# A change to a kernel

A Trainium2 kernel in Tile for eight cores. Each change is traced through the code before it is run; then its result is given, and at the end why.

## The inputs

From the reference program:

~~~python
kernel_name = 'mk_sandwich_d1_jaxref_r4_2120cc'
_drawn_inputs = setup_float32
def setup_float32(seed: int=0):
    np.random.seed(seed)
    _w = jnp.asarray
    def _L0_attn_setup():
        import jax, jax.numpy as jnp
        import numpy as np
        DIM = 512
        HIDDEN = 1024
        BATCH = 4
        SEQ = 512
        key = jax.random.key(0)
        ks = jax.random.split(key, 4)
        scale_in = 1.0 / np.sqrt(DIM)
        scale_out = 1.0 / np.sqrt(HIDDEN)
        return {'x': jax.random.normal(ks[0], (BATCH, SEQ, DIM), dtype=jnp.float32), 'W_in': jax.random.normal(ks[1], (HIDDEN, DIM), dtype=jnp.float32) * scale_in, 'b_in': jnp.zeros((HIDDEN,), dtype=jnp.float32), 'W_out': jax.random.normal(ks[2], (DIM, HIDDEN), dtype=jnp.float32) * scale_out, 'b_out': jnp.zeros((DIM,), dtype=jnp.float32), 'gamma': jnp.ones((HIDDEN,), dtype=jnp.float32), 'beta': jnp.zeros((HIDDEN,), dtype=jnp.float32)}
    _L0_attn_in = _L0_attn_setup()
    def _L0_ffn_setup():
        import jax, jax.numpy as jnp
        import numpy as np
        B, S, H, I = (1, 64, 512, 1536)
        def _quantized_matmul(x, w, scale):
            wq = w.astype(jnp.float8_e4m3fn).astype(x.dtype)
            y = jnp.einsum('bsi,io->bso', x, wq)
            return y * scale
        key = jax.random.key(0)
        ks = jax.random.split(key, 7)
        return {'x': jax.random.normal(ks[0], (B, S, H), dtype=jnp.float32), 'gate_w': jax.random.normal(ks[1], (H, I), dtype=jnp.float32) * 0.02, 'up_w': jax.random.normal(ks[2], (H, I), dtype=jnp.float32) * 0.02, 'down_w': jax.random.normal(ks[3], (I, H), dtype=jnp.float32) * 0.02, 'gate_scale': jax.random.uniform(ks[4], (I,), dtype=jnp.float32, minval=0.5, maxval=1.5), 'up_scale': jax.random.uniform(ks[5], (I,), dtype=jnp.float32, minval=0.5, maxval=1.5), 'down_scale': jax.random.uniform(ks[6], (H,), dtype=jnp.float32, minval=0.5, maxval=1.5)}
    _L0_ffn_in = _L0_ffn_setup()
    _d = {'L0_attn_x': _L0_attn_in['x'], 'L0_attn_W_in': _L0_attn_in['W_in'], 'L0_attn_b_in': _L0_attn_in['b_in'], 'L0_attn_W_out': _L0_attn_in['W_out'], 'L0_attn_b_out': _L0_attn_in['b_out'], 'L0_attn_gamma': _L0_attn_in['gamma'], 'L0_attn_beta': _L0_attn_in['beta'], 'L0_ffn_gate_w': _L0_ffn_in['gate_w'], 'L0_ffn_up_w': _L0_ffn_in['up_w'], 'L0_ffn_down_w': _L0_ffn_in['down_w'], 'L0_ffn_gate_scale': _L0_ffn_in['gate_scale'], 'L0_ffn_up_scale': _L0_ffn_in['up_scale'], 'L0_ffn_down_scale': _L0_ffn_in['down_scale']}
    _x0 = _d['L0_attn_x']
    _d['L0_attn_x'] = jax.random.normal(jax.random.fold_in(jax.random.key(0), 1), (2, 1024, 512), dtype=_x0.dtype)
    del _x0
    return _d
def setup_float32(seed=0):
    import zlib
    import numpy as np
    out = dict(_drawn_inputs(seed))
    spreads = {'L0_attn_b_in': (0.0, 0.1),
     'L0_attn_b_out': (0.0, 0.1),
     'L0_attn_gamma': (1.0, 0.2),
     'L0_attn_beta': (0.0, 0.1)}
    factors = {}
    for name, (base, spread) in spreads.items():
        noise = np.random.default_rng([zlib.crc32(name.encode()), seed]).standard_normal(out[name].shape)
        drawn = base * np.exp(spread * noise) if base else spread * noise
        out[name] = jnp.asarray(drawn.astype(out[name].dtype))
    for name, factor in factors.items():
        out[name] = (out[name] * factor).astype(out[name].dtype)
    return out
def setup_inputs():
    return {k: jnp.asarray(v).astype(jnp.bfloat16) for k, v in setup_float32(0).items()}
~~~

## The kernel

This version passes the check below.

~~~python
import numpy as np
import concourse.bass as bass
from concourse import mybir
from concourse.kernels.custom_comms.operand import get_peer_info
from concourse.libnrt import PhysicalAddress, logical_to_physical_core_id
from concourse.masks import make_identity
BF = mybir.dt.bfloat16
F32 = mybir.dt.float32
I32 = mybir.dt.int32
U16 = mybir.dt.uint16
ACT = mybir.ActivationFunctionType
OP = mybir.AluOpType
L = 8
H = L // 2
WARM = 64
TOK = 256
HALO = WARM + L
HC = HALO // L
T = HALO + TOK
C = TOK // L
CC = C + 1
TC = HC + C
NS = 4
EPS = 1e-5
NQ = 1536
WORDER = (("d", 0), ("g", 0), ("g", 1), ("d", 1), ("g", 2), ("g", 3), ("d", 2), ("u", 0), ("u", 1), ("d", 3), ("u", 2), ("u", 3))
def input_shard_spec():
    return {}
def kernel(tc, ins, outs):
    nc = tc.nc
    x, out = ins["L0_attn_x"], outs[0]
    xf = x[:, :, :].rearrange("b s d -> (b s) d")
    w_in, w_out = ins["L0_attn_W_in"], ins["L0_attn_W_out"]
    pid_sp = nc.sync.partition_id()
    mask_np = np.ones((8, 128), np.float32)
    mask_np[0] = 0.0
    mask_np[4] = 0.0
    mask_dram = nc.inline_tensor(mask_np)
    with tc.tile_pool(name="const", bufs=1) as cp, tc.tile_pool(name="work", bufs=2) as wp, \
            tc.tile_pool(name="psz", bufs=6, space=bass.MemoryType.PSUM) as ppz, \
            tc.tile_pool(name="psb", bufs=2, space=bass.MemoryType.PSUM) as ppb, \
            tc.manual_schedule():
        def psz(shape, dt, nm):
            return ppz.tile(shape, dt, name=nm, tag="z")
        def psb(shape, dt, nm):
            return ppb.tile(shape, dt, name=nm, tag="b")
        win = [cp.tile([128, 2, 512], BF, name=f"win{i}") for i in range(4)]
        w_in_v = w_in[:, :].rearrange("(g p) d -> p g d", p=128)
        xt = [cp.tile([128, 512], BF, name=f"xt{i}") for i in range(2)]
        xh = cp.tile([HALO, 512], BF, name="xh")
        def half_rows(v, h):
            return v.rearrange("(c h e) d -> h c e d", h=2, e=H)[h]
        for i in range(2):
            nc.scalar.dma_start(out=win[i][:], in_=w_in_v[:, 2 * i:2 * i + 2, :])
        nc.sync.dma_start(out=xt[0][:], in_=half_rows(xf[bass.ds(pid_sp * TOK, TOK), :], 0))
        nc.sync.dma_start(out=xt[1][:], in_=half_rows(xf[bass.ds(pid_sp * TOK, TOK), :], 1))
        hoff = (pid_sp * TOK + (2048 - HALO)) % 2048
        nc.sync.dma_start(out=xh[:], in_=xf[bass.ds(hoff, HALO), :])
        for i in range(2, 4):
            nc.sync.dma_start(out=win[i][:], in_=w_in_v[:, 2 * i:2 * i + 2, :])
        mask = cp.tile([128, 1], F32, name="mask")
        nc.sync.dma_start(out=mask[:], in_=mask_dram[bass.ds(pid_sp, 1), :].rearrange("o p -> p o"))
        wout = cp.tile([128, 4, 1024], BF, name="wout")
        for i in range(2):
            nc.sync.dma_start(out=wout[:, 2 * i:2 * i + 2, :],
                              in_=w_out[256 * i:256 * i + 256, :].rearrange("(k p) h -> p k h", p=128))
        bout = cp.tile([1, 512], BF, name="bout")
        nc.sync.dma_start(out=bout[:], in_=ins["L0_attn_b_out"][:].rearrange("(o d) -> o d", o=1))
        gw = ins["L0_ffn_gate_w"][:, :].rearrange("(k p) i -> p k i", p=128)
        uw = ins["L0_ffn_up_w"][:, :].rearrange("(k p) i -> p k i", p=128)
        dw = ins["L0_ffn_down_w"][:, :].rearrange("(k p) h -> p k h", p=128)
        raw = {}
        dsc = cp.tile([128, 512], BF, name="dsc")
        for nm, k in WORDER:
            t = cp.tile([128, NQ], BF, name=f"raw{nm}{k}")
            if nm == "d":
                nc.sync.dma_start(out=t[:].rearrange("p (a h) -> p a h", a=3), in_=dw[:, 3 * k:3 * k + 3, :])
            else:
                nc.sync.dma_start(out=t[:], in_=(gw if nm == "g" else uw)[:, k, :])
            raw[nm, k] = t
        nc.sync.dma_start(out=dsc[:], in_=ins["L0_ffn_down_scale"][:].rearrange("(o d) -> o d", o=1).broadcast_to([128, 512]))
        ident = cp.tile([128, 128], BF, name="ident")
        make_identity(nc, ident[:])
        vec = cp.tile([48, 128], BF, name="vec")
        for nm, r0, n in (("L0_attn_gamma", 0, 8), ("L0_attn_b_in", 8, 8), ("L0_attn_beta", 16, 8),
                          ("L0_ffn_gate_scale", 24, 12), ("L0_ffn_up_scale", 36, 12)):
            nc.gpsimd.dma_start(out=vec[r0:r0 + n, :], in_=ins[nm][:].rearrange("(g p) -> g p", p=128))
        zero = cp.tile([128, 512], BF, name="zero")
        nc.vector.memset(zero[:], 0.0)
        stall = cp.tile([128, 9, 9], F32, name="stall")
        nc.vector.memset(stall[:], 0.0)
        nc.vector.memset(stall[:, :, 8:9], 512 * EPS)
        mvall = cp.tile([128, 9, 2], F32, name="mvall")
        rsall = cp.tile([128, 9], F32, name="rsall")
        mhalf = cp.tile([128, 1], F32, name="mhalf")
        nc.vector.memset(mhalf[:], -0.5)
        ones = cp.tile([1, 128], BF, name="ones")
        nc.vector.memset(ones[:], 1.0)
        onec = cp.tile([128, 1], BF, name="onec")
        nc.vector.memset(onec[:], 1.0)
        init = cp.tile([128, 2, CC], BF, name="init")
        nc.gpsimd.memset(init[:], 0.0)
        def spin(n, cols=512):
            wu = psz([128, 512], F32, "wu")
            for _ in range(n):
                nc.tensor.matmul(wu[:, :cols], lhsT=zero[:, :128], rhs=zero[:, :cols], start=True, stop=True)
        def stats(src, parts, n):
            nc.vector.bn_stats(out=stall[:parts, n, 0:6], in_=src)
            nc.vector.bn_aggr(out=mvall[:parts, n, :], in_=stall[:parts, n, :])
            nc.gpsimd.tensor_tensor(out=rsall[:parts, n:n + 1], in0=mvall[:parts, n, 1:2], in1=mhalf[:parts, :], op=OP.pow)
        def center(out, src, parts, n):
            nc.vector.tensor_scalar(out=out, in0=src, scalar1=mvall[:parts, n, 0:1], scalar2=rsall[:parts, n:n + 1],
                                    op0=OP.subtract, op1=OP.mult)
        winT = cp.tile([128, 8, 4, 128], BF, name="winT")
        def win_t(g, eng, ps=psb):
            pt = ps([128, 4, 128], BF, "pt")
            for k in range(4):
                nc.tensor.transpose(pt[:, k, :], win[g // 2][:, g % 2, k * 128:(k + 1) * 128], ident[:])
            (nc.vector.tensor_copy if eng is nc.vector else nc.scalar.copy)(winT[:, g, :, :], pt[:])
        xT = cp.tile([128, 4, T], BF, name="xT")
        xTm = xT[:, :, HALO:].rearrange("p k (c h e) -> p k h c e", h=2, e=H)
        def x_t(n, eng):
            parts = srcs[n][1]
            pt = psb([128, 4, 128], BF, "ptx")
            for k in range(4):
                nc.tensor.transpose(pt[:, k, :parts], xns[n][:parts, k * 128:(k + 1) * 128], ident[:parts, :parts])
            copy = nc.vector.tensor_copy if eng is nc.vector else nc.scalar.copy
            if n < 2:
                copy(xTm[:, :, n, :, :], pt[:].rearrange("p k (c e) -> p k c e", e=H))
            else:
                copy(xT[:, :, :HALO], pt[:, :, :HALO])
        srcs = ((xt[0], 128), (xt[1], 128), (xh, HALO))
        xns = [wp.tile([128, 512], BF, name=f"xn{n}") for n in range(3)]
        def bn(n):
            src, parts = srcs[n]
            nc.vector.bn_stats(out=stall[:parts, n, 0:6], in_=src[:, :])
        def agg(n):
            parts = srcs[n][1]
            nc.vector.bn_aggr(out=mvall[:parts, n, :], in_=stall[:parts, n, :])
            nc.gpsimd.tensor_tensor(out=rsall[:parts, n:n + 1], in0=mvall[:parts, n, 1:2], in1=mhalf[:parts, :], op=OP.pow)
        def norm(n):
            src, parts = srcs[n]
            center(xns[n][:parts, :], src[:, :], parts, n)
        spin(5)
        win_t(0, nc.scalar)
        win_t(1, nc.scalar)
        win_t(2, nc.scalar)
        win_t(3, nc.scalar)
        bn(0)
        agg(0)
        bn(2)
        agg(2)
        norm(0)
        bn(1)
        agg(1)
        norm(2)
        norm(1)
        spin(4)
        pv = psb([128, 48], BF, "pv")
        nc.tensor.transpose(pv[:], vec[:], ident[:48, :48])
        vT = cp.tile([128, 48], F32, name="vT")
        nc.vector.tensor_copy(vT[:], pv[:])
        x_t(0, nc.scalar)
        win_t(4, nc.scalar, psz)
        win_t(5, nc.scalar, psz)
        bias = cp.tile([128, 8], F32, name="bias")
        nc.vector.tensor_add(bias[:], vT[:, 8:16], vT[:, 16:24])
        for j in range(2):
            nc.gpsimd.tensor_scalar(out=init[:, j, 0:1], in0=mask[:], scalar1=-1.0, scalar2=1.0, op0=OP.mult, op1=OP.mult)
            nc.gpsimd.tensor_copy(init[:, j, 1:2], mask[:])
        diag = [cp.tile([128, 2, 128], BF, name=f"diag{i}") for i in range(NS)]
        for g in range(8):
            nc.gpsimd.tensor_scalar(out=diag[g // 2][:, g % 2, :], in0=ident[:], scalar1=vT[:, g:g + 1],
                                    scalar2=1.0, op0=OP.mult, op1=OP.mult)
        U = [cp.tile([128, 2, T], BF, name=f"U{i}") for i in range(NS)]
        Uv = [u[:].rearrange("p g (c e) -> p g c e", e=L) for u in U]
        pus = {}
        def u_mm(gs, n):
            for g in gs:
                if g not in pus:
                    pus[g] = psz([128, T], F32, "pu")
                pu, u = pus[g], U[g // 2]
                out = pu[:, HALO:].rearrange("p (c h e) -> p h c e", h=2, e=H)[:, n] if n < 2 else pu[:, :HALO]
                rhs = (lambda k: xTm[:, k, n, :, :]) if n < 2 else (lambda k: xT[:, k, :HALO])
                for k in range(4):
                    nc.tensor.matmul(out, lhsT=winT[:, g, k, :], rhs=rhs(k), start=(k == 0), stop=(k == 3), skip_group_check=True)
                if n == 2:
                    nc.vector.tensor_scalar(out=u[:, g % 2, :HALO], in0=pu[:, :HALO], scalar1=bias[:, g:g + 1], scalar2=mask[:, 0:1],
                                            op0=OP.add, op1=OP.mult)
                elif n == 1:
                    if g % 2:
                        nc.vector.tensor_scalar(out=u[:, g % 2, HALO:], in0=pu[:, HALO:], scalar1=bias[:, g:g + 1], scalar2=None, op0=OP.add)
                    else:
                        nc.scalar.activation(u[:, g % 2, HALO:], pu[:, HALO:], ACT.Identity, bias=bias[:, g:g + 1])
        u_mm((0, 1), 0)
        x_t(2, nc.vector)
        u_mm((2, 3), 0)
        x_t(1, nc.vector)
        u_mm(range(4), 2)
        win_t(6, nc.scalar)
        win_t(7, nc.scalar)
        u_mm(range(4), 1)
        u_mm(range(4, 8), 2)
        u_mm(range(4, 8), 0)
        u_mm(range(4, 8), 1)
        xc = [cp.tile([128, 512], F32, name=f"xc{h}") for h in range(2)]
        vx1 = cp.tile([128, 2], F32, name="vx1")
        nc.gpsimd.tensor_scalar(out=vx1[:], in0=mvall[:, 0:2, 1], scalar1=1.0, scalar2=1.0, op0=OP.add, op1=OP.mult)
        for h in range(2):
            nc.gpsimd.tensor_scalar(out=xc[h][:], in0=xt[h][:], scalar1=mvall[:, h, 0:1], scalar2=2.0 / 512, op0=OP.subtract, op1=OP.mult)
        woT = cp.tile([128, 8, 512], BF, name="woT")
        wot = {}
        def wout_t(g, half):
            if half == 0:
                wot[g] = psb([128, 4, 128], BF, "pto")
            for k in range(2 * half, 2 * half + 2):
                nc.tensor.transpose(wot[g][:, k, :], wout[:, k, g * 128:(g + 1) * 128], ident[:])
            if half:
                nc.vector.tensor_copy(woT[:, g, :], wot[g][:].rearrange("p a b -> p (a b)"))
        def quant(nm, k):
            r = raw[nm, k]
            tag = "d" if nm == "d" else "w"
            m = wp.tile([128, NQ], BF, name="qm" + tag)
            tt = wp.tile([128, NQ], BF, name="qt" + tag)
            yield lambda: nc.vector.tensor_scalar(out=m[:].bitcast(U16), in0=r[:].bitcast(U16), scalar1=0x7F80, scalar2=None, op0=OP.bitwise_and)
            yield lambda: nc.vector.tensor_scalar(out=m[:], in0=m[:], scalar1=2.0 ** -6, scalar2=24.0, op0=OP.max, op1=OP.mult)
            if nm == "d":
                nc.gpsimd.tensor_add(tt[:], r[:], m[:])
                nc.gpsimd.tensor_sub(r[:], tt[:], m[:])
            else:
                yield lambda: nc.vector.tensor_add(tt[:], r[:], m[:])
                yield lambda: nc.vector.tensor_sub(r[:], tt[:], m[:])
        def scale_down(k):
            v = raw["d", k][:].rearrange("p (a h) -> p a h", a=3)
            nc.vector.tensor_tensor(out=v, in0=v, in1=dsc[:].unsqueeze(1).broadcast_to([128, 3, 512]), op=OP.mult)
        def dve_work():
            for nm, k in WORDER:
                yield from quant(nm, k)
            for k in range(4):
                yield lambda k=k: scale_down(k)
        st0 = [cp.tile([128, 2, CC], BF, name=f"st{i}") for i in range(NS)]
        S = [[cp.tile([128, 2, CC, H], BF, name=f"S{h}_{i}") for i in range(NS)] for h in range(2)]
        AHEAD = 2
        def run(steps, after=None):
            zs = {}
            def prefill(n):
                if n < len(steps):
                    i, c0, cols, e, _, _ = steps[n]
                    zs[n] = psz([128, 2, CC], F32, "z")
                    nc.tensor.matmul(zs[n][:, :, :cols], lhsT=ident[:], rhs=Uv[i][:, :, c0:c0 + cols, e], start=True, stop=False,
                                     skip_group_check=True)
            for n in range(AHEAD):
                prefill(n)
            for n, (i, c0, cols, e, src, dst) in enumerate(steps):
                z = zs.pop(n)
                for j in range(2):
                    nc.tensor.matmul(z[:, j, :cols], lhsT=diag[i][:, j, :], rhs=src(j), start=False, stop=True, skip_group_check=True)
                nc.scalar.activation(dst, z[:, :, :cols], ACT.Tanh)
                prefill(n + AHEAD)
                if after:
                    after(n)
        def main_pass(lo, first):
            steps = []
            for t in range(L):
                h, e = divmod(t, H)
                for i in range(NS):
                    if e:
                        src = (lambda j, i=i, h=h, e=e: S[h][i][:, j, lo:, e - 1])
                    elif h:
                        src = (lambda j, i=i: S[0][i][:, j, lo:, H - 1])
                    else:
                        src = (lambda j, i=i: first(i, j))
                    steps.append((i, WARM // L + lo, CC - lo, t, src, S[h][i][:, :, lo:, e]))
            return steps
        pys = [None, None]
        def y_part(h, g):
            if g < 0:
                nc.tensor.matmul(pys[h][:], lhsT=ones[:], rhs=bout[:], start=True, stop=False)
            else:
                nc.tensor.matmul(pys[h][:], lhsT=S[h][g // 2][:, g % 2, 1:, :], rhs=woT[:, g, :], start=False, stop=(g == 7))
        steps = []
        cur = [init for _ in range(NS)]
        for k in range(WARM):
            for i in range(NS):
                nt = st0[i] if k == WARM - 1 else wp.tile([128, 2, CC], BF, name=f"s{i}")
                steps.append((i, k // L, CC, k % L, (lambda j, t=cur[i]: t[:, j, :]), nt[:]))
                cur[i] = nt
        steps += main_pass(0, lambda i, j: st0[i][:, j, :])
        recv = [nc.dram_tensor(f"recv{h}", [8, 128, 512], BF) for h in range(2)]
        work = dve_work()
        def filler(n):
            k, i = divmod(n, NS)
            if i == NS - 1:
                if 2 <= k < 18:
                    wout_t((k - 2) // 2, k % 2)
                if k >= 18 or k % 2 == 0:
                    op = next(work, None)
                    if op:
                        op()
            if k >= WARM + H:
                m = n - (WARM + H) * NS
                if m == 0:
                    pys[0] = psb([128, 512], F32, "py")
                if m < 9:
                    y_part(0, m - 1)
        run(steps, filler)
        for op in work:
            op()
        flag = cp.tile([1, 4], I32, name="flag")
        def differ(c0):
            D = cp.tile([128, NS, 2, C], BF, name="D")
            for i in range(NS):
                nc.vector.tensor_tensor(out=D[:, i, :, c0:], in0=st0[i][:, :, 1 + c0:], in1=S[1][i][:, :, c0:C, H - 1], op=OP.not_equal)
            return D
        def any_differ(D, c0):
            pf = psz([1, 2, C], F32, "pf")
            for i in range(NS):
                nc.tensor.matmul(pf[:, :, c0:], lhsT=onec[:], rhs=D[:, i, :, c0:], start=(i == 0), stop=(i == NS - 1))
            nc.vector.tensor_reduce(out=flag[:, 0:1], in_=pf[:, :, c0:], op=OP.max, axis=mybir.AxisListType.XY)
            return pf
        warm = cp.tile([128, 1], F32, name="warm")
        nc.scalar.activation(warm[:], mhalf[:], ACT.Silu)
        pys[1] = psb([128, 512], F32, "py")
        for g in range(-1, 8):
            y_part(1, g)
        res = [cp.tile([128, 512], BF, name=f"res{h}") for h in range(2)]
        x1 = [cp.tile([128, 512], F32, name=f"x1{i}") for i in range(2)]
        f = [cp.tile([128, 12, 128], BF, name=f"f{h}") for h in range(2)]
        hT = [[cp.tile([128, 2, 128], BF, name=f"hT{h}_{a}") for a in range(2)] for h in range(2)]
        cov = cp.tile([128, 2], F32, name="cov")
        v2 = cp.tile([128, 2], F32, name="v2")
        mr = cp.tile([128, 2], F32, name="mr")
        m2 = cp.tile([128, 2], F32, name="m2")
        r2 = cp.tile([128, 2], F32, name="r2")
        def mid(h):
            n = 3 + h
            one = slice(h, h + 1)
            r, my = rsall[:, n:n + 1], mvall[:, n, 0:1]
            nc.vector.bn_stats(out=stall[:, n, 0:6], in_=pys[h][:])
            nc.vector.bn_aggr(out=mvall[:, n, :], in_=stall[:, n, :])
            nc.gpsimd.tensor_tensor(out=r, in0=mvall[:, n, 1:2], in1=mhalf[:], op=OP.pow)
            yield
            junk = wp.tile([128, 512], BF, name="junk")
            nc.vector.tensor_tensor_reduce(out=junk[:], in0=pys[h][:], in1=xc[h][:], scale=1.0, scalar=0.0, op0=OP.mult, op1=OP.add,
                                           accum_out=cov[:, one])
            yield
            nc.vector.scalar_tensor_tensor(out=v2[:, one], in0=r, scalar=-EPS, in1=cov[:, one], op0=OP.mult, op1=OP.add)
            nc.vector.tensor_scalar(out=v2[:, one], in0=v2[:, one], scalar1=r, scalar2=vx1[:, one], op0=OP.mult, op1=OP.add)
            nc.gpsimd.tensor_tensor(out=r2[:, one], in0=v2[:, one], in1=mhalf[:], op=OP.pow)
            nc.gpsimd.tensor_tensor(out=mr[:, one], in0=my, in1=r, op=OP.mult)
            nc.vector.scalar_tensor_tensor(out=x1[h][:], in0=pys[h][:], scalar=r, in1=xt[h][:], op0=OP.mult, op1=OP.add)
            nc.vector.tensor_scalar(out=m2[:, one], in0=my, scalar1=r, scalar2=mvall[:, h, 0:1], op0=OP.mult, op1=OP.add)
            yield
            hn = [wp.tile([128, 256], BF, name=f"hn{a}") for a in range(2)]
            for a in range(2):
                nc.vector.tensor_scalar(out=hn[a][:], in0=x1[h][:, 256 * a:256 * a + 256], scalar1=m2[:, one], scalar2=r2[:, one],
                                        op0=OP.subtract, op1=OP.mult)
            yield
            for a in range(2):
                pt = psz([128, 2, 128], BF, "pth")
                for k in range(2):
                    nc.tensor.transpose(pt[:, k, :], hn[a][:, k * 128:(k + 1) * 128], ident[:])
                (nc.vector.tensor_copy if a and h else nc.scalar.copy)(hT[h][a][:], pt[:])
        def shift(h):
            nc.gpsimd.tensor_scalar(out=x1[h][:], in0=x1[h][:], scalar1=mr[:, h:h + 1], scalar2=1.0, op0=OP.subtract, op1=OP.mult)
        spin(3)
        first, other = mid(0), mid(1)
        for _ in range(4):
            next(first)
        next(other)
        next(first, None)
        next(other)
        D = differ(0)
        def gate_up(h, j):
            pgu = psz([128, 2, 128], F32, "pgu")
            for a, nm in enumerate(("g", "u")):
                for k in range(4):
                    nc.tensor.matmul(pgu[:, a, :], lhsT=raw[nm, k][:, j * 128:(j + 1) * 128], rhs=hT[h][k // 2][:, k % 2, :],
                                     start=(k == 0), stop=(k == 3))
            sg = wp.tile([128, 128], BF, name="sg")
            nc.scalar.activation(sg[:], pgu[:, 0, :], ACT.Silu, scale=vT[:, 24 + j:25 + j])
            nc.vector.scalar_tensor_tensor(out=f[h][:, j, :], in0=pgu[:, 1, :], scalar=vT[:, 36 + j:37 + j], in1=sg[:],
                                           op0=OP.mult, op1=OP.mult)
        def down(h):
            pd = psb([128, 512], F32, "pd")
            for k in range(12):
                nc.tensor.matmul(pd[:], lhsT=f[h][:, k, :], rhs=raw["d", k // 3][:, (k % 3) * 512:(k % 3 + 1) * 512],
                                 start=(k == 0), stop=(k == 11))
            return pd
        def tail(h, pd):
            stats(pd[:], 128, 7 + h)
            y = wp.tile([128, 512], F32, name="y2")
            for a in (slice(0, 256), slice(256, 512)):
                center(y[:, a], pd[:, a], 128, 7 + h)
            for a in (slice(0, 256), slice(256, 512)):
                nc.vector.tensor_add(res[h][:, a], y[:, a], x1[h][:, a])
        of = out[:, :, :].rearrange("b s d -> (b s) d").rearrange("(r c h e) d -> h c e r d", r=8, h=2, e=H)
        ob = out[:, :, :].rearrange("b s d -> (b s) d").rearrange("(c h e) d -> h c (e d)", h=2, e=H)
        def gather(cc, h):
            engines = [mybir.EngineType.Pool, mybir.EngineType.SP] + ([mybir.EngineType.Activation] if h else [])
            for arm in tc.SwitchCoreId(engines):
                rank = arm.logical % 8
                pa = [PhysicalAddress.from_phys(logical_to_physical_core_id(arm.logical - rank + r, arm.node_id_4), node_id=arm.node_id_4)
                      for r in range(8)]
                if rank:
                    to = get_peer_info(arm.pa, pa[0])
                    cc.remote_dma(recv[h][rank], res[h][:], remote_sem=cc.sems[h], pid=to.peer_pid,
                                  routing_id=to.peer_routing_id, dma_engine_mask=to.peer_dma_mask)
                else:
                    cc.wait_entry_barrier(synchronizes=[recv[h][:]])
                    n = sum(bin(get_peer_info(pa[r], pa[0]).peer_dma_mask).count("1") for r in range(1, 8))
                    cc.wait_inc(cc.sems[h], n, acquire=[recv[h][:]])
                    nc.sync.dma_start(out=of[h, :, :, 0, :], in_=res[h][:])
                    for a, b in ((1, 4), (4, 8)):
                        (nc.scalar if h and a == 1 else nc.sync).dma_start(out=ob[h, a * C:b * C, :], in_=recv[h][a:b].rearrange("r (c e) d -> (r c) (e d)", e=H))
        with tc.collective(replica_groups=[list(range(8))], shared_outs=[recv[0][:], recv[1][:]], sems=2) as cc:
            for j in range(12):
                gate_up(0, j)
                if j in (0, 1, 4):
                    next(other, None)
                if j == 2:
                    any_differ(D, 0)
            shift(0)
            shift(1)
            for j in range(2):
                gate_up(1, j)
            pd = down(0)
            for j in range(2, 6):
                gate_up(1, j)
            tail(0, pd)
            gather(cc, 0)
            for j in range(6, 12):
                gate_up(1, j)
            pd = down(1)
            tail(1, pd)
            gather(cc, 1)
~~~

## The check

Each version is built for the chip and then run in the instruction-level simulator with its race detector on. The run must end, and the outputs must be finite and agree with the reference within bounds. A version can fail by a data race, a semaphore race, a deadlock, NaN or inf, wrong values, a read of memory that it has not written, or a refusal by the build. The simulator fills memory that was never written with NaN and refuses most reads of bytes that still belong to an earlier tile. Tile gives a tile its slot at its first write; tiles of one tag take their slots in the order in which the code first writes them, while other ready work may be reordered; a deadlock over slots is found when the kernel is built. The race detector takes semaphore waits and drains, with what follows from them, as order. Queue order serves between TensorE's matmuls and transposes, except in the row-tile case below; on another engine it does not order a compute instruction's write after an earlier compute instruction's read, whatever the distance. It also counts as data races, when nothing orders them, two engines on one PSUM bank and 32-partition quadrant, reads included; two matmuls from different row tiles of one tiling mode into one bank and quadrant; and two Pool instructions in which different Q7 cores both read or both write the same 16 partitions, the cores being counted from each operand's start partition. A wait on an engine's compute instruction covers its earlier compute instructions. Most reads of SBUF or PSUM bytes last written under another tensor's name are refused, padding included.

## Change 1, to the kernel above

~~~diff
--- before.py
+++ after.py
@@ -96,8 +96,8 @@
         nc.vector.memset(mhalf[:], -0.5)
         ones = cp.tile([1, 128], BF, name="ones")
         nc.vector.memset(ones[:], 1.0)
-        onec = cp.tile([128, 1], BF, name="onec")
-        nc.vector.memset(onec[:], 1.0)
+        onef = cp.tile([128, 1], F32, name="onef")
+        nc.vector.memset(onef[:], 1.0)
         init = cp.tile([128, 2, CC], BF, name="init")
         nc.gpsimd.memset(init[:], 0.0)
         def spin(n, cols=512):
@@ -306,22 +306,24 @@
         run(steps, filler)
         for op in work:
             op()
-        flag = cp.tile([1, 4], I32, name="flag")
-        def differ(c0):
-            D = cp.tile([128, NS, 2, C], BF, name="D")
-            for i in range(NS):
-                nc.vector.tensor_tensor(out=D[:, i, :, c0:], in0=st0[i][:, :, 1 + c0:], in1=S[1][i][:, :, c0:C, H - 1], op=OP.not_equal)
-            return D
-        def any_differ(D, c0):
-            pf = psz([1, 2, C], F32, "pf")
-            for i in range(NS):
-                nc.tensor.matmul(pf[:, :, c0:], lhsT=onec[:], rhs=D[:, i, :, c0:], start=(i == 0), stop=(i == NS - 1))
-            nc.vector.tensor_reduce(out=flag[:, 0:1], in_=pf[:, :, c0:], op=OP.max, axis=mybir.AxisListType.XY)
-            return pf
+        D = cp.tile([128, NS, 2, C], BF, name="D")
+        flag = cp.tile([1, 1], F32, name="flag")
+        dabs = cp.tile([128, NS * 2 * C], BF, name="dabs")
+        dsum = cp.tile([128, 1], F32, name="dsum")
+        def differ(i, c0):
+            nc.gpsimd.tensor_sub(D[:, i, :, c0:], st0[i][:, :, 1 + c0:], S[1][i][:, :, c0:C, H - 1])
+        def flag_sum():
+            nc.scalar.activation(dabs[:], D[:].rearrange("p i g c -> p (i g c)"), ACT.Abs, accum_out=dsum[:])
+        def flag_up():
+            pf = psz([1, 1], F32, "pf")
+            nc.tensor.matmul(pf[:], lhsT=dsum[:], rhs=onef[:], start=True, stop=True)
+            nc.scalar.copy(flag[:], pf[:])
+        def flagged():
+            return nc.values_load(flag[:].bitcast(I32), min_val=0, max_val=0x7FFFFFFF) > 0
         warm = cp.tile([128, 1], F32, name="warm")
         nc.scalar.activation(warm[:], mhalf[:], ACT.Silu)
         pys[1] = psb([128, 512], F32, "py")
-        for g in range(-1, 8):
+        for g in range(-1, 6):
             y_part(1, g)
         res = [cp.tile([128, 512], BF, name=f"res{h}") for h in range(2)]
         x1 = [cp.tile([128, 512], F32, name=f"x1{i}") for i in range(2)]
@@ -363,14 +365,73 @@
                 (nc.vector.tensor_copy if a and h else nc.scalar.copy)(hT[h][a][:], pt[:])
         def shift(h):
             nc.gpsimd.tensor_scalar(out=x1[h][:], in0=x1[h][:], scalar1=mr[:, h:h + 1], scalar2=1.0, op0=OP.subtract, op1=OP.mult)
-        spin(3)
-        first, other = mid(0), mid(1)
-        for _ in range(4):
+        def mids():
+            first, other = mid(0), mid(1)
             next(first)
-        next(other)
+            yield
+            next(first)
+            next(first)
+            next(first)
+            next(other)
+            yield first, other
+        def again(n):
+            for _ in range(n):
+                for i in range(NS):
+                    nc.vector.tensor_copy(st0[i][:, :, 1:], S[1][i][:, :, :C, H - 1])
+                run(main_pass(1, lambda i, j: st0[i][:, j, 1:]))
+        def recheck():
+            for i in range(NS):
+                differ(i, 1)
+            flag_sum()
+            flag_up()
+            return flagged()
+        def from_the_start():
+            pid = nc.partition_id()
+            for i in range(NS):
+                nc.vector.memset(S[1][i][:, :, 0, H - 1], 0.0)
+            with tc.For_i(0, pid % 4 + 1) as b:
+                rows = xf[bass.ds((pid // 4) * 1024 + b * TOK, TOK), :]
+                for h in range(2):
+                    nc.sync.dma_start(out=xt[h][:], in_=half_rows(rows, h))
+                for h in range(2):
+                    bn(h)
+                    agg(h)
+                    norm(h)
+                    x_t(h, nc.scalar)
+                pus.clear()
+                for g in range(8):
+                    u_mm((g,), 0)
+                    u_mm((g,), 1)
+                with tc.For_i(0, C) as _:
+                    again(1)
+                for i in range(NS):
+                    nc.vector.tensor_copy(S[1][i][:, :, 0, H - 1], S[1][i][:, :, C, H - 1])
+        differ(0, 0)
+        differ(1, 0)
+        stages = mids()
+        next(stages)
+        differ(2, 0)
+        differ(3, 0)
+        flag_sum()
+        flag_up()
+        for g in range(6, 8):
+            y_part(1, g)
+        first, other = next(stages)
+        with tc.If(flagged()):
+            again(1)
+            with tc.If(recheck()):
+                again(4)
+                with tc.If(recheck()):
+                    from_the_start()
+            for h in range(2):
+                for g in range(-1, 8):
+                    y_part(h, g)
+            redo = mids()
+            next(redo)
+            next(redo)
+        spin(1)
         next(first, None)
         next(other)
-        D = differ(0)
         def gate_up(h, j):
             pgu = psz([128, 2, 128], F32, "pgu")
             for a, nm in enumerate(("g", "u")):
@@ -418,8 +479,6 @@
                 gate_up(0, j)
                 if j in (0, 1, 4):
                     next(other, None)
-                if j == 2:
-                    any_differ(D, 0)
             shift(0)
             shift(1)
             for j in range(2):
~~~

### Trace

1. The diff, hunk by hunk.
 - Hunk 1: `onec` (BF, [128,1]) becomes `onef` (F32, [128,1]).
 - Hunk 2a: `D` [128,4,2,32] BF is allocated once; `flag` becomes F32 [1,1]; `dabs` [128,256] BF and `dsum` [128,1] F32 are new. `differ` moves to Pool as a subtraction, `flag_sum` is an ACT Abs with accumulator, `flag_up` is one matmul into a tag "z" tile plus a copy, and `flagged` loads the value.
 - Hunk 2b: `y_part(1, g)` now runs for g = -1..5; g = 6, 7 come later.
 - Hunk 3: `mids`, `again`, `recheck`, `from_the_start` are new, with three nested `tc.If` and two `For_i`. The bodies use tags "z" and "b", `xt`, `xns`, `xT`, `U`, `S`, `st0`, `pys`. `spin(3)` becomes `spin(1)`.
 - Hunk 4: the `any_differ` call at j == 2 goes.

2. Hunk 1. Does anyone still read `onec`? Its only reader was `any_differ`, which is removed. `onef` is memset whole before `flag_up` reads it. Closed.

3. `differ(i, 0)`: shapes. CC = 33, C = 32. `st0[i][:, :, 1:]` is [128,2,32]; `S[1][i][:, :, 0:32, 3]` is [128,2,32]; the output is D[:, i], [128,2,32]. All are SBUF operands, legal on Pool. `st0[i]` was written whole at k = 63 (`nt = st0[i]`, cols = CC), and S[1][i] at e = 3 by `main_pass(0, ...)`. Four calls, i = 0..3, fill D before `flag_sum` reads all 256 columns. Do the Q7 cores overlap? Every operand starts at partition 0, so each core keeps its own 16 partitions. Closed.

4. `flag_sum` and `flag_up`. The output `dabs` has 256 columns as does the rearranged D; `accum_out=dsum[:]` is F32. The matmul has lhsT [128,1] F32 and rhs [128,1] F32, so the output is [1,1] F32 in PSUM; both operands have one dtype. `nc.scalar.copy(flag[:], pf[:])` reads PSUM on ACT, which is allowed. Is Abs available after the Silu warm-up? The Trainium skill's ScalarE page lists abs among the fillers of every set. A non-negative float has a non-negative int32 pattern, so `> 0` means the sum is non-zero. Closed.

5. The split of `y_part(1, g)`. The group g = -1..5 starts with `start=True`, `pf` uses a different pool's bank, and g = 6, 7 finish with stop at 7. Does another matmul clear the bits of that bank in between? `flag_up` writes a "z" bank, and two live tiles never share a bank. Does `mids` read pys[1] too early? Its first part runs `next(first)`, which reads pys[0] only; `next(other)` comes after `next(stages)`, behind g = 7. Closed.

6. `mids` and the generators. Second part: `first` runs to its fourth yield (stats, junk, x1 and m2, hn), `other` to its first. After the If, `next(first, None)` does the transposes of `hn` and `next(other)` the covariance. In the If, `redo = mids()` builds fresh generators with their own `hn`; the outer `first` still holds the old `hn` list. If the branch were taken, `hT[0]` would come from the old normalised rows. That is a value fault only when the flag is non-zero. The parent passes without any correction, so whether the branch runs on this data cannot be read from the lines.

7. PSUM slots. Tag "z" has 6 bufs and tag "b" 2, together 8 banks, the whole PSUM. Which "b" tiles are live on entering the If? `wot[g]` tiles end at k = 17 with their copies to `woT`. `pys[0] = psb(...)` is taken at m == 0, k = 68. `pys[1] = psb(...)` follows after `run`. No other `psb` call stands between. So the two slots are pys[0] and pys[1].

8. When may those be released? A release depends on all accessors of the tile. For pys[0] they include, inside the outer If after the inner ones, `for h in range(2): for g in range(-1, 8): y_part(h, g)` and the redone `mid(0)`, whose first parts read `pys[h][:]`. `y_part` writes `pys[h][:]`, the same tile object; no line in the branch rebinds `pys`. pys[1] has these too, and after the If `next(other)` reads it in `tensor_tensor_reduce`, then again for `x1` at j == 0. Both tiles are therefore held across the whole inner branch.

9. Does anything inside the branch ask for a "b" tile before those accessors? `from_the_start` calls `x_t(h, nc.scalar)`, whose line is `pt = psb([128, 4, 128], BF, "ptx")`, tag "b", followed by four transposes into it. First trip, h = 0: the slots are pys[0] and pys[1], both live, and ptx has no slot at its first write. The slot it needs comes free only after `y_part(0, 7)` and the reads of the redone `mid(0)`, which the code places after the nested If containing ptx. An If is scheduled as a unit, and under `tc.manual_schedule()` it keeps its place in the written order, so the later `y_part` cannot be moved in front of the inner body.

10. Could the cycle be avoided because the branch may never run? Slots are given out when the kernel is built, with the branch bodies traced by Python whatever the flag's value. Could the `start=True` of `y_part(h, -1)` count as a new tile? It overwrites the same tile; the slot belongs to the tile, not to its contents. Could a third slot exist? `tc.tile_pool(name="psb", bufs=2, ...)` fixes two. The suspicion stands.

11. The "z" users in the branch, for comparison. `again` keeps two or three `z` tiles live through `AHEAD = 2`; each ends at its Tanh. In `from_the_start`, `pus.clear()` makes each `u_mm((g,), 0)` take a new tile, evacuated by `u_mm((g,), 1)` before the next g. `pf` ends at its copy. Six slots suffice. `recheck` uses c0 = 1, leaving column 0 of D from the first pass. No cycle here.

12. Other new accesses. `rows` starts at `(pid // 4) * 1024 + b * 256` with b at most 3, at most 1024 + 768 + 256 = 2048 rows, inside `xf`. The loop's last b is the core's own block, so `xt` ends with the same rows. In `again`, main_pass(1) has cols = 32 and starts at chunk 9, and `src` is `st0[i][:, j, 1:]`, 32 columns. Consistent. The builder's handling of `values_load` and of `For_i` without a step is not printed and carries no verdict.

13. Hunk 4. Removing the j == 2 call drops one "z" tile and a DVE reduction whose result nobody read. Nothing waits on it.

14. Weighing. The stale `hn` of step 6 needs the flag set and a kernel that runs. The slot cycle of steps 7 to 10 is independent of data and is met at the build: a third tag "b" tile is requested in `from_the_start` while both slots are held by pys[0] and pys[1], which are used again afterwards. The forecast is a deadlock over slots found when the kernel is built.

Verdict before the run: it deadlocks (chance of passing: 8 in 100).

### Result

The version deadlocked.

~~~text
concourse.bass_interp.DeadlockException: Deadlock detected!
Tile ptx_3256 (needed by I-2527, BassTileConditionalBlock from kernel.py::422) is waiting for a slot of tag 'b' of pool 'psb' (bufs=2); all of that tag's slots are held by py_2188, py_2275.
If the tiles on a line above must be live at the same time, raise bufs= for their tag or give some of them another tag.
Core 0, ins I-3532, InstMatmult from kernel.py::278 deadlocked waiting for instruction I-2527, BassTileConditionalBlock from kernel.py::422 to start in instruction I-3532
Core 0, ins I-3533, InstMatmult from kernel.py::280 deadlocked waiting for instruction I-3090, InstActivation from kernel.py::258 to complete in instruction I-3533
Core 0, ins I-3533, InstMatmult from kernel.py::280 deadlocked waiting for instruction I-3394, InstActivation from kernel.py::258 to complete in instruction I-3533
Core 0, ins I-3533, InstMatmult from kernel.py::280 deadlocked wait
~~~

## Trying a fix

Step 9 holds: `ptx_3256` needs tag "b", held by `py_2188` and `py_2275`; the `y_part` matmul I-3532 waits for block I-2527. Moving only the fallback's transposes to tag "z" keeps `pys`. The stale rows of step 6 need `hn` tiles shared by both passes.

~~~diff
--- before.py
+++ after.py
@@ -120,7 +120,7 @@
         xT = cp.tile([128, 4, T], BF, name="xT")
         xTm = xT[:, :, HALO:].rearrange("p k (c h e) -> p k h c e", h=2, e=H)
-        def x_t(n, eng):
+        def x_t(n, eng, ps=psb):
             parts = srcs[n][1]
-            pt = psb([128, 4, 128], BF, "ptx")
+            pt = ps([128, 4, 128], BF, "ptx")
             for k in range(4):
                 nc.tensor.transpose(pt[:, k, :parts], xns[n][:parts, k * 128:(k + 1) * 128], ident[:parts, :parts])
@@ -330,4 +330,5 @@
         f = [cp.tile([128, 12, 128], BF, name=f"f{h}") for h in range(2)]
         hT = [[cp.tile([128, 2, 128], BF, name=f"hT{h}_{a}") for a in range(2)] for h in range(2)]
+        hns = [[cp.tile([128, 256], BF, name=f"hn{h}_{a}") for a in range(2)] for h in range(2)]
         cov = cp.tile([128, 2], F32, name="cov")
         v2 = cp.tile([128, 2], F32, name="v2")
@@ -354,5 +355,5 @@
             nc.vector.tensor_scalar(out=m2[:, one], in0=my, scalar1=r, scalar2=mvall[:, h, 0:1], op0=OP.mult, op1=OP.add)
             yield
-            hn = [wp.tile([128, 256], BF, name=f"hn{a}") for a in range(2)]
+            hn = hns[h]
             for a in range(2):
                 nc.vector.tensor_scalar(out=hn[a][:], in0=x1[h][:, 256 * a:256 * a + 256], scalar1=m2[:, one], scalar2=r2[:, one],
@@ -398,5 +399,5 @@
                     agg(h)
                     norm(h)
-                    x_t(h, nc.scalar)
+                    x_t(h, nc.scalar, psz)
                 pus.clear()
                 for g in range(8):
~~~

Each `ptx` ends at its copy into `xT` before the next `pu` is needed, so six "z" slots suffice and no "b" tile is requested in the branch. Four fixed `hn` tiles take 2 KiB per partition, as the two double-buffered tags did. The first deadlock may have hidden a fault in the nested loops or the flag load; tracing, at least, got past them. A pass is likely. Chance of passing: 77 in 100.

The patched version passed the check.

The build now gets past slot allocation and the run passes, so the patch cures the deadlock by moving only the fallback's transposes to "z"; the patched version was not run on a chip. It adds no needless order and gives up no part of the change. The shared `hn` tiles mend step 6's stale rows by the code, but no run tested that hunk alone, and nothing printed shows that the branch was taken.

## Why change 1 failed

The rule is that a slot stays held until every accessor of its tile is done; it comes from the Tile scheme, and the message agrees with it. Before the change no conditional block stood between the uses of the two `py` tiles, and `x_t` was called only before `pys[0]` was taken, so no third "b" tile was asked for while both were live.

On a chip. The build stops while the instructions are being ordered, so no program exists and nothing reaches a chip.

The trace in hindsight. The verdict before the run was right. Step 9 decided it, and step 10 rightly made it independent of the flag.

One phrase is loose. Step 6 has "Second part: `first` runs to its fourth yield (stats, junk, x1 and m2, hn)": `first` does reach its fourth yield there, but its stats belong to the part before the first yield of `mids`, and of the four `next(first)` calls the second part holds only the three later ones.

The stale `hn` of step 6 is a second fault by the code, one of values and only where the flag is set. In the patched version the redone `mid(0)` writes the tiles that the outer `first` transposes. Nothing shown tells whether a run set the flag.

To carry over. When a correction branch in Tile reuses a helper that allocates a PSUM tile, list the tiles of that tag that were first written before the helper's call and are used after it, be it behind the branch or later in an enclosing branch, as with `pys[0]` here. If they leave fewer slots of `bufs` than the helper needs at once, and their later uses cannot be ordered before it, the build deadlocks even if the branch would never be taken. A branch that redoes work must also write the tiles that the code after it reads.
